# A change to a kernel

A Trainium2 kernel in Tile for eight cores. Each change is traced through the code before it is run; then its result is given, and at the end why.

## The inputs

From the reference program:

~~~python
kernel_name = 'mk_adj_preln_d1_adj_r2_b2a7dd'
_drawn_inputs = setup_float32
def setup_float32(seed: int=0):
    np.random.seed(seed)
    _w = jnp.asarray
    def _rec_inputs():
        import jax
        import jax.numpy as jnp
        _gk = jax.random.key(0)
        x = 7.22e-05 + 1 * jax.random.normal(jax.random.fold_in(_gk, 1), (4096, 512), jnp.float32)
        _a = jax.random.bernoulli(jax.random.fold_in(_gk, 2), 0.00195312, (4096, 4096))
        _a = jnp.logical_or(_a, jnp.swapaxes(_a, -1, -2))
        _a = jnp.logical_or(_a, jnp.eye(4096, dtype=bool))
        _af = _a.astype(jnp.float32)
        adj = _af
        return (x, adj)
    x, adj = _rec_inputs()
    def _L0_gnn_setup():
        import jax, jax.numpy as jnp
        import numpy as np
        N = 4096
        D = 512
        key = jax.random.key(0)
        ks = jax.random.split(key, 13)
        w_scale = 1.0 / np.sqrt(D)
        inp = {'query': jax.random.normal(ks[0], (N, D), dtype=jnp.float32), 'key': jax.random.normal(ks[1], (N, D), dtype=jnp.float32), 'value': jax.random.normal(ks[2], (N, D), dtype=jnp.float32), 'adj_matrix': jax.random.randint(ks[3], (N, N), 0, 2).astype(jnp.float32), 'Wq': jax.random.normal(ks[4], (D, D), dtype=jnp.float32) * w_scale, 'bq': jax.random.normal(ks[5], (D,), dtype=jnp.float32) * 0.01, 'Wk': jax.random.normal(ks[6], (D, D), dtype=jnp.float32) * w_scale, 'bk': jax.random.normal(ks[7], (D,), dtype=jnp.float32) * 0.01, 'Wv': jax.random.normal(ks[8], (D, D), dtype=jnp.float32) * w_scale, 'bv': jax.random.normal(ks[9], (D,), dtype=jnp.float32) * 0.01, 'Wm': jax.random.normal(ks[10], (D, D), dtype=jnp.float32) * w_scale, 'bm': jax.random.normal(ks[11], (D,), dtype=jnp.float32) * 0.01}
        return inp
    _L0_gnn_all = _L0_gnn_setup()
    _L0_gnn_in = {k: v for k, v in _L0_gnn_all.items() if k in ('key', 'value', 'Wq', 'bq', 'Wk', 'bk', 'Wv', 'bv', 'Wm', 'bm')}
    del _L0_gnn_all
    return {'x': x, 'adj': adj, 'L0_gnn_key': _L0_gnn_in['key'], 'L0_gnn_value': _L0_gnn_in['value'], 'L0_gnn_Wq': _L0_gnn_in['Wq'], 'L0_gnn_bq': _L0_gnn_in['bq'], 'L0_gnn_Wk': _L0_gnn_in['Wk'], 'L0_gnn_bk': _L0_gnn_in['bk'], 'L0_gnn_Wv': _L0_gnn_in['Wv'], 'L0_gnn_bv': _L0_gnn_in['bv'], 'L0_gnn_Wm': _L0_gnn_in['Wm'], 'L0_gnn_bm': _L0_gnn_in['bm']}
def setup_float32(seed=0):
    import zlib
    import numpy as np
    out = dict(_drawn_inputs(seed))
    spreads = {}
    factors = {'L0_gnn_bq': 64.0, 'L0_gnn_bk': 64.0, 'L0_gnn_bv': 6.089, 'L0_gnn_bm': 5.69}
    for name, (base, spread) in spreads.items():
        noise = np.random.default_rng([zlib.crc32(name.encode()), seed]).standard_normal(out[name].shape)
        drawn = base * np.exp(spread * noise) if base else spread * noise
        out[name] = jnp.asarray(drawn.astype(out[name].dtype))
    for name, factor in factors.items():
        out[name] = (out[name] * factor).astype(out[name].dtype)
    return out
def setup_inputs():
    return {k: jnp.asarray(v).astype(jnp.bfloat16) for k, v in setup_float32(0).items()}
~~~

## The kernel

This version passes the check below.

~~~python
from contextlib import ExitStack
import concourse.bass as bass
from concourse import mybir
from concourse.libnrt import PhysicalAddress, get_dma_mask_from_physical, logical_to_physical_core_id
from concourse.masks import make_identity
BF = mybir.dt.bfloat16
F32 = mybir.dt.float32
ACT = mybir.ActivationFunctionType
ALU = mybir.AluOpType
AX = mybir.AxisListType
N, D, P, R = 4096, 512, 128, 8
ROWS = N // R
NT = ROWS // P
DC = D // P
MC = N // P
OC = D // R
MW = 1024
NEG = -1e9
SCALE = 1.0 / 64.0 / NEG
THR = 1e-5 / 1e9
EPS = 1e-5
def input_shard_spec():
    rows = ("core_a", "core_b", "hbm")
    return {"x": (rows, None), "adj": (rows, None), "L0_gnn_Wm": (rows, None), "L0_gnn_bm": (rows,)}
def kernel(tc, ins, outs):
    nc = tc.nc
    x, adj = ins["x"], ins["adj"]
    key, value = ins["L0_gnn_key"], ins["L0_gnn_value"]
    Wq, Wk, Wv, Wm = (ins["L0_gnn_W" + c] for c in "qkvm")
    bq, bk, bv, bm = (ins["L0_gnn_b" + c] for c in "qkvm")
    out = outs[0]
    groups = [list(range(R))]
    with (
        tc.sbuf_pool(name="const", bufs=1) as cp,
        tc.sbuf_pool(name="small", bufs=2) as sp,
        tc.sbuf_pool(name="hp", bufs=4) as hp,
        tc.psum_pool(name="ps_s", bufs=2) as ps_s,
        tc.psum_pool(name="ps_u", bufs=2) as ps_u,
        ExitStack() as stage,
    ):
        ps_m = stage.enter_context(tc.psum_pool(name="ps_m", bufs=2))
        xs = cp.tile([P, NT, D], BF, name="xs")
        wqk = cp.tile([P, 2, DC, D], BF, name="wqk")
        wq, wk = wqk[:, 0], wqk[:, 1]
        wv = cp.tile([P, DC, D], BF, name="wv")
        wmT = cp.tile([P, DC, OC], BF, name="wmT")
        keyT = cp.tile([P, DC, N], BF, name="keyT")
        adjs = cp.tile([P, NT, N], BF, name="adjs")
        vals = cp.tile([P, MC, D], BF, name="vals")
        bcol = cp.tile([P, 3, DC], BF, name="bcol")
        bm_row = cp.tile([1, OC], BF, name="bm_row")
        tbs = [cp.tile([P, N], F32, name=f"tb{t}") for t in range(NT)]
        order = tc.manual_schedule(
            engines={
                mybir.EngineType.PE, mybir.EngineType.DVE, mybir.EngineType.Activation, mybir.EngineType.SP
            }
        )
        order.__enter__()
        warm = cp.tile([P, D], BF, name="warm")
        nc.vector.memset(warm[:], 0.0)
        brow = cp.tile([3 * DC, P], BF, name="brow")
        def load_x(t, n=1):
            nc.sync.dma_start(
                out=xs[:, t : t + n, :], in_=x[t * P : (t + n) * P, :].rearrange("(t p) d -> p t d", p=P)
            )
        def load_w(w, W, c, n, eng=nc.sync):
            eng.dma_start(out=w[:, c : c + n, :], in_=W[c * P : (c + n) * P, :].rearrange("(c p) d -> p c d", p=P))
        load_w(wq, Wq, 0, 1)
        load_w(wk, Wk, 0, 1, nc.scalar)
        load_x(0)
        load_w(wk, Wk, 1, 1, nc.scalar)
        load_w(wq, Wq, 1, 1)
        load_w(wq, Wq, 2, 2)
        load_w(wk, Wk, 2, 2)
        load_x(1)
        for i, b in enumerate((bq, bk, bv)):
            nc.gpsimd.dma_start(out=brow[i * DC : (i + 1) * DC, :], in_=b.rearrange("(c p) -> c p", p=P))
        adj_r = adj.rearrange("(t p) m -> p t m", p=P)
        def transpose_key(g):
            cols = slice(g * 512, (g + 1) * 512)
            nc.sync.dma_start_transpose(out=keyT[:, :, cols], in_=key[cols, :])
        def load_adj01(g):
            cols = slice(g * 512, (g + 1) * 512)
            nc.sync.dma_start(out=adjs[:, 0:2, cols], in_=adj_r[:, 0:2, cols])
        load_x(2, 2)
        for g in range(2):
            transpose_key(g)
            load_adj01(g)
        def load_adj(t, half, eng=nc.sync):
            cols = slice(half * 2048, half * 2048 + 2048)
            eng.dma_start(out=adjs[:, t, cols], in_=adj_r[:, t, cols])
        val_r = value.rearrange("(c p) d -> p c d", p=P)
        def load_value(g, eng=nc.sync, n=4):
            eng.dma_start(out=vals[:, g * 2 : g * 2 + n, :], in_=val_r[:, g * 2 : g * 2 + n, :])
        ident = cp.tile([P, P], BF, name="ident")
        make_identity(nc, ident[:])
        nc.gpsimd.dma_start(out=bm_row[:], in_=bm[None, :])
        ones = cp.tile([1, P], BF, name="ones")
        nc.gpsimd.memset(ones[:], 1.0)
        epst = cp.tile([P, 1], F32, name="epst")
        nc.vector.memset(epst[:], EPS)
        hT = cp.tile([P, DC, 2 * P], BF, name="hT")
        mv = cp.tile([P, NT, 2], F32, name="mv")
        rstd = cp.tile([P, NT], F32, name="rstd")
        nmr = cp.tile([P, NT], F32, name="nmr")
        sts = [None] * NT
        def stats_part(t, g, n, of):
            if g == 0:
                sts[t] = hp.tile([P, of, 6], F32, name="st")
            for i in range(g, g + n):
                nc.vector.bn_stats(out=sts[t][:, i, :], in_=xs[:, t, i * D // of : (i + 1) * D // of])
        def deviation(t):
            nc.vector.bn_aggr(out=mv[:, t, :], in_=sts[t][:])
        def root(t):
            tt = slice(t, t + 1)
            nc.scalar.activation(out=rstd[:, tt], in_=mv[:, t, 1:2], func=ACT.Sqrt, bias=epst[:], scale=1.0)
        hs = [None] * 2
        h23 = cp.tile([P, 2, D], BF, name="h23")
        hT23 = cp.tile([P, 2, DC, P], BF, name="hT23")
        def invert(t):
            tt = slice(t, t + 1)
            nc.vector.reciprocal(out=rstd[:, tt], in_=rstd[:, tt])
        def normalize(t):
            tt = slice(t, t + 1)
            if t >= 2:
                nc.vector.scalar_tensor_tensor(
                    out=nmr[:, tt], in0=mv[:, t, 0:1], scalar=-1.0, in1=rstd[:, tt], op0=ALU.mult, op1=ALU.mult
                )
                nc.scalar.activation(
                    out=h23[:, t - 2, :], in_=xs[:, t, :], func=ACT.Relu, bias=nmr[:, tt], scale=rstd[:, tt]
                )
                return
            hs[t] = hp.tile([P, D], BF, name="h")
            nc.vector.tensor_scalar(
                out=hs[t][:], in0=xs[:, t, :], scalar1=mv[:, t, 0:1], scalar2=rstd[:, tt],
                op0=ALU.subtract, op1=ALU.mult,
            )
        def transpose_h(t):
            pt = ps_s.tile([P, DC, P], BF, name="pt", tag="ps")
            for c in range(DC):
                nc.tensor.transpose(pt[:, c, :], hs[t][:, c * P : (c + 1) * P], ident[:])
            tt = slice(t * P, (t + 1) * P)
            if t == 0:
                nc.scalar.activation(out=hT[:, :, tt], in_=pt[:], func=ACT.Relu)
            else:
                nc.vector.tensor_scalar(out=hT[:, :, tt], in0=pt[:], scalar1=0.0, scalar2=None, op0=ALU.max)
        pw = ps_s.tile([P, D], F32, name="pw", tag="ps")
        def keep_warm(n, w=D):
            for _ in range(n):
                nc.tensor.matmul(pw[:, 0:w], warm[:, 0:P], warm[:, 0:w], start=True, stop=True)
        m1 = cp.tile([P, DC, D], BF, name="m1")
        bcols = cp.tile([P, 2 * DC + 1], F32, name="bcols")
        w1 = cp.tile([P, DC], BF, name="w1")
        bqb = cp.tile([P, DC, P], BF, name="bqb")
        qT = cp.tile([P, DC, ROWS], BF, name="qT")
        crow = cp.tile([P, NT], F32, name="crow")
        pm = [None] * DC
        def m1_part(f, cs):
            if cs[0] == 0:
                pm[f] = (ps_u if f < 2 else ps_m).tile([P, D], F32, name="pm", tag="pu" if f < 2 else "m")
            for c in cs:
                nc.tensor.matmul(
                    pm[f][:], wq[:, c, f * P : (f + 1) * P], wk[:, c, :], start=c == 0, stop=c == DC - 1
                )
        def m1_evac(f):
            (nc.vector.tensor_copy if f == 1 else nc.scalar.copy)(out=m1[:, f, :], in_=pm[f][:])
        def bias_columns():
            pb = ps_s.tile([P, 2 * DC + 1], F32, name="pb", tag="ps")
            for w, b, k in ((wk, 0, 0), (wq, 1, DC)):
                for i in range(DC):
                    for c in range(DC):
                        nc.tensor.matmul(
                            pb[:, k + i : k + i + 1], w[:, c, i * P : (i + 1) * P], bcol[:, b, c : c + 1],
                            start=c == 0, stop=c == DC - 1,
                        )
            for c in range(DC):
                nc.tensor.matmul(
                    pb[:, 2 * DC :], bqb[:, c, :], bcol[:, 1, c : c + 1], start=c == 0, stop=c == DC - 1
                )
            nc.vector.tensor_scalar(out=bcols[:], in0=pb[:], scalar1=SCALE, scalar2=None, op0=ALU.mult)
            nc.vector.tensor_copy(out=w1[:], in_=pb[:, DC : 2 * DC])
        def project_q(t):
            tt = slice(t * P, (t + 1) * P)
            pq = (ps_u if t < 2 else ps_m).tile([P, DC, P], F32, name="pq", tag="pu" if t < 2 else "m")
            for i in range(DC):
                for c in range(DC):
                    nc.tensor.matmul(
                        pq[:, i, :], m1[:, c, i * P : (i + 1) * P], hT[:, c, tt] if t < 2 else hT23[:, t - 2, c, :],
                        start=c == 0, stop=c == DC - 1,
                    )
            nd = DC if t < 2 else 2
            nc.vector.scalar_tensor_tensor(
                out=qT[:, 0:nd, tt], in0=pq[:, 0:nd, :], scalar=SCALE,
                in1=bcols[:, 0:nd].unsqueeze(2).to_broadcast([P, nd, P]), op0=ALU.mult, op1=ALU.add,
            )
            for i in range(nd, DC):
                nc.scalar.activation(
                    out=qT[:, i, tt], in_=pq[:, i, :], func=ACT.Identity, bias=bcols[:, i : i + 1], scale=SCALE
                )
        def row_const(t):
            tt = slice(t * P, (t + 1) * P)
            pc = (ps_m if t < 2 else ps_u).tile([P, 1], F32, name="pc", tag="m" if t < 2 else "pu")
            for c in range(DC):
                nc.tensor.matmul(
                    pc[:], hT[:, c, tt] if t < 2 else hT23[:, t - 2, c, :], w1[:, c : c + 1],
                    start=c == 0, stop=c == DC - 1,
                )
            nc.vector.tensor_scalar(
                out=crow[:, t : t + 1], in0=pc[:], scalar1=SCALE, scalar2=bcols[:, 2 * DC : 2 * DC + 1],
                op0=ALU.mult, op1=ALU.add,
            )
        keep_warm(5)
        keep_warm(1, 256)
        stats_part(0, 0, 1, 1)
        deviation(0)
        root(0)
        invert(0)
        normalize(0)
        for f in range(DC):
            m1_part(f, (0,))
        for f in range(DC):
            m1_part(f, (1,))
        transpose_h(0)
        pbt = ps_s.tile([P, 3 * DC], BF, name="pbt", tag="ps")
        nc.tensor.transpose(pbt[:], brow[:], ident[0 : 3 * DC, 0 : 3 * DC])
        nc.vector.tensor_copy(out=bcol[:].rearrange("p a b -> p (a b)"), in_=pbt[:])
        nc.gpsimd.tensor_copy(out=bqb[:], in_=bcol[:, 0, :].unsqueeze(2).to_broadcast([P, DC, P]))
        stats_part(1, 0, 1, 1)
        deviation(1)
        m1_part(0, (2, 3))
        m1_evac(0)
        root(1)
        m1_part(1, (2, 3))
        m1_evac(1)
        invert(1)
        normalize(1)
        m1_part(2, (2, 3))
        m1_evac(2)
        m1_part(3, (2, 3))
        m1_evac(3)
        stats_part(2, 0, 1, 1)
        deviation(2)
        bias_columns()
        transpose_h(1)
        root(2)
        stats_part(3, 0, 1, 1)
        deviation(3)
        invert(2)
        root(3)
        normalize(2)
        project_q(0)
        invert(3)
        normalize(3)
        project_q(1)
        row_const(0)
        row_const(1)
        bvb = cp.tile([P, DC, P], BF, name="bvb")
        nc.gpsimd.tensor_copy(out=bvb[:], in_=bcol[:, 2, :].unsqueeze(2).to_broadcast([P, DC, P]))
        sm = cp.tile([P, NT, 2], F32, name="sm")
        rs = cp.tile([P, NT], F32, name="rs")
        mx = cp.tile([P, NT, 4], F32, name="mx")
        def magnitude(t, g):
            cols = slice(g * MW, (g + 1) * MW)
            nc.scalar.activation(out=adjs[:, t, cols], in_=tbs[t][:, cols], func=ACT.Abs)
        def scores(t, m0, w=MW, pool=ps_s, mag=True):
            if w < MW and m0 % MW == 0:
                head[t] = ps_s.tile([P, MW], F32, name="ps", tag="ps")
            off = m0 % MW
            ps = head[t][:, off : off + w] if w < MW else pool.tile([P, w], F32, name="ps", tag="ps")
            for s in range(0, w, 512):
                for c in range(DC):
                    nc.tensor.matmul(
                        ps[:, s : s + 512], qT[:, c, t * P : (t + 1) * P], keyT[:, c, m0 + s : m0 + s + 512],
                        start=c == 0, stop=c == DC - 1,
                    )
            cols = slice(m0, m0 + w)
            nc.vector.scalar_tensor_tensor(
                out=tbs[t][:, cols], in0=ps[:], scalar=crow[:, t : t + 1], in1=adjs[:, t, cols],
                op0=ALU.add, op1=ALU.mult,
            )
            if w == MW and mag:
                magnitude(t, m0 // MW)
        def flag(t, g):
            f = adjs[:, t, g * MW : (g + 1) * MW]
            nc.vector.tensor_scalar(out=f, in0=f, scalar1=THR, scalar2=None, op0=ALU.is_lt)
        def fill(t, g):
            cols = slice(g * MW, (g + 1) * MW)
            tb = tbs[t][:, cols]
            nc.vector.tensor_tensor_reduce(
                out=tb, in0=adjs[:, t, cols], in1=tb, op0=ALU.add, op1=ALU.max,
                scale=NEG, scalar=-3e38, accum_out=mx[:, t, g : g + 1],
            )
        pT = [tb[:].bitcast(BF)[:, 0:N].rearrange("p (c n) -> p c n", n=P) for tb in tbs]
        nms = [None] * NT
        def row_max(t):
            nms[t] = sp.tile([P, 1], F32, name="nm")
            nc.vector.tensor_reduce(out=nms[t][:], in_=mx[:, t, :], axis=AX.X, op=ALU.max, negate=True)
        def softmax_half(t, k):
            if k == 0 and nms[t] is None:
                row_max(t)
            cols = slice(k * (N // 2), (k + 1) * (N // 2))
            nc.scalar.activation(
                out=adjs[:, t, cols], in_=tbs[t][:, cols], func=ACT.Exp, bias=nms[t][:], scale=1.0,
                accum_out=sm[:, t, k : k + 1],
            )
            nc.sync.dma_start_transpose(
                out=pT[t][:, k * (MC // 2) : (k + 1) * (MC // 2), :], in_=adjs[:, t, cols]
            )
        def softmax(t):
            softmax_half(t, 0)
            softmax_half(t, 1)
        def row_scale(t):
            tt = slice(t, t + 1)
            nc.vector.tensor_tensor(out=rs[:, tt], in0=sm[:, t, 0:1], in1=sm[:, t, 1:2], op=ALU.add)
            nc.vector.reciprocal(out=rs[:, tt], in_=rs[:, tt])
        m2 = wqk[:].rearrange("p a c d -> p (a c d)")[:, 0 : R * (DC + 1) * OC].rearrange(
            "p (r c f) -> p r c f", r=R, f=OC
        )
        m2_mine = cp.tile([P, DC + 1, OC], BF, name="m2_mine")
        def combine_out():
            p2 = ps_u.tile([P, DC + 1, OC], F32, name="p2", tag="pu")
            for i in range(DC + 1):
                for c in range(DC):
                    lhsT = wv[:, c, i * P : (i + 1) * P] if i < DC else bvb[:, c, :]
                    nc.tensor.matmul(
                        p2[:, i, :], lhsT, wmT[:, c, :], start=c == 0, stop=i < DC and c == DC - 1
                    )
            nc.tensor.matmul(p2[:, DC, :], ones[:], bm_row[:], start=False, stop=True)
            nc.scalar.copy(out=m2_mine[:], in_=p2[:])
            with tc.collective(replica_groups=groups, shared_outs=[m2], sems=1) as cc:
                inc = cc.remote_dma_broadcast_einops(
                    m2.rearrange("p r c f -> p r (c f)"), m2_mine[:].rearrange("p c f -> p (c f)"),
                    remote_sem=cc.sems[0], repeat="R p f -> S p R f",
                )
                cc.wait_inc(cc.sems[0], inc, acquire=[m2])
        head = [None] * 2
        scores(0, 0, 512)
        transpose_key(2)
        load_adj01(2)
        nc.sync.dma_start_transpose(
            out=hT23[:].rearrange("p t c n -> p (t c) n"), in_=h23[:].rearrange("p t d -> p (t d)")
        )
        for g in range(3, 6):
            transpose_key(g)
            load_adj01(g)
        transpose_key(6)
        nc.sync.dma_start(out=adjs[:, 2, 0:MW], in_=adj_r[:, 2, 0:MW])
        transpose_key(7)
        load_adj01(6)
        load_adj01(7)
        nc.sync.dma_start_transpose(out=wmT[:], in_=Wm[:, :])
        nc.sync.dma_start(out=wv[:], in_=Wv.rearrange("(c p) d -> p c d", p=P))
        nc.sync.dma_start(out=adjs[:, 2, MW : 2 * MW], in_=adj_r[:, 2, MW : 2 * MW])
        load_value(0)
        load_value(2)
        scores(1, 0, 512)
        nc.scalar.activation(out=warm[:, 0:1], in_=epst[:], func=ACT.Exp)
        scores(0, 512, 512)
        scores(1, 512, 512)
        magnitude(0, 0)
        magnitude(1, 0)
        scores(0, 1024, 512)
        scores(1, 1024, 512)
        flag(0, 0)
        project_q(2)
        row_const(2)
        flag(1, 0)
        fill(0, 0)
        project_q(3)
        row_const(3)
        scores(0, 1536, 512)
        magnitude(0, 1)
        scores(1, 1536, 512)
        magnitude(1, 1)
        fill(1, 0)
        flag(0, 1)
        fill(0, 1)
        stage.close()
        ps_x = stage.enter_context(tc.psum_pool(name="ps_x", bufs=1))
        scores(0, 2048)
        flag(1, 1)
        scores(1, 2048, pool=ps_x, mag=False)
        magnitude(1, 2)
        flag(0, 2)
        fill(0, 2)
        scores(2, 0, mag=False)
        scores(0, 3072)
        scores(1, 3072, pool=ps_x, mag=False)
        flag(0, 3)
        fill(0, 3)
        row_max(0)
        fill(1, 1)
        combine_out()
        load_adj(2, 1, nc.scalar)
        softmax_half(0, 0)
        load_value(4)
        magnitude(1, 3)
        load_adj(3, 0, nc.scalar)
        flag(1, 2)
        softmax_half(0, 1)
        load_value(6)
        load_adj(3, 1)
        xb = tbs[0][:, N // 2 :].rearrange("p (t d) -> p t d", d=D)
        def out_bias(t):
            nc.vector.tensor_tensor(
                out=xb[:, t, :].rearrange("p (r f) -> p r f", f=OC),
                in0=xs[:, t, :].rearrange("p (r f) -> p r f", f=OC), in1=m2[:, :, DC, :], op=ALU.add,
            )
        pus = [None] * NT
        def pv(t, k):
            if k == 0:
                pus[t] = ps_u.tile([P, D], F32, name="pu", tag="pu")
            for c in range(k * 8, k * 8 + 8):
                nc.tensor.matmul(pus[t][:], pT[t][:, c, :], vals[:, c, :], start=c == 0, stop=c == MC - 1)
        us, uTs = [None] * NT, [None] * NT
        def u_evac(t):
            us[t] = sp.tile([P, D], BF, name="u")
            nc.scalar.activation(out=us[t][:], in_=pus[t][:], func=ACT.Copy, scale=rs[:, t : t + 1])
        def u_transpose(t):
            uTs[t] = sp.tile([P, DC, P], BF, name="uT")
            nc.sync.dma_start_transpose(out=uTs[t][:], in_=us[t][:])
        dst = out.rearrange("(r t p) f -> t p r f", r=R, t=NT)
        o = wv
        def project_out(t):
            po = ps_m.tile([P, D], F32, name="po", tag="m")
            for c in range(DC):
                nc.tensor.matmul(po[:], uTs[t][:, c, :], m2[:, :, c, :], start=c == 0, stop=c == DC - 1)
            if t == 0:
                nc.vector.tensor_tensor(out=o[:, t, :], in0=po[:], in1=xb[:, t, :], op=ALU.add)
            else:
                finish(t, po, slice(0, D))
        puT = {}
        def pvT(t, d, parts=(0, 1)):
            if 0 in parts:
                pool, tag = (ps_m, "m") if (t, d) in ((1, 1), (1, 2)) else (ps_u, "pu")
                puT[t, d] = pool.tile([P, P], F32, name="put", tag=tag)
            pu = puT[t, d]
            for c in range(parts[0] * MC // 2, (parts[-1] + 1) * MC // 2):
                nc.tensor.matmul(
                    pu[:], vals[:, c, d * P : (d + 1) * P], pT[t][:, c, :], start=c == 0, stop=c == MC - 1
                )
            if 1 not in parts:
                return
            if d == 0:
                uTs[t] = sp.tile([P, DC, P], BF, name="uT")
            copy = nc.vector.tensor_copy if (t == 1 and d > 0) or (t == NT - 1 and d == DC - 1) else nc.scalar.copy
            copy(out=uTs[t][:, d, :], in_=pu[:])
        def finish(t, po, cols):
            nc.vector.scalar_tensor_tensor(
                out=o[:, t, cols], in0=po[:], scalar=rs[:, t : t + 1], in1=xb[:, t, cols],
                op0=ALU.mult, op1=ALU.add,
            )
        H = D // 2
        pos = [None] * 2
        def project_last(c):
            for k in range(2):
                if c == 0:
                    pos[k] = ps_s.tile([P, H], F32, name="poh", tag="ps")
                nc.tensor.matmul(
                    pos[k][:], uTs[3][:, c, :], m2[:, k * R // 2 : (k + 1) * R // 2, c, :],
                    start=c == 0, stop=c == DC - 1,
                )
                if c == DC - 1:
                    finish(3, pos[k], slice(k * H, (k + 1) * H))
        load_value(8)
        load_value(10)
        magnitude(2, 0)
        scores(2, 1024)
        fill(1, 2)
        scores(2, 2048)
        flag(1, 3)
        fill(1, 3)
        softmax_half(1, 0)
        load_value(12)
        load_value(14)
        softmax_half(1, 1)
        row_scale(0)
        scores(2, 3072, pool=ps_x)
        stage.close()
        ps_m = stage.enter_context(tc.psum_pool(name="ps_n", bufs=2))
        scores(3, 0)
        flag(2, 0)
        fill(2, 0)
        flag(2, 1)
        fill(2, 1)
        scores(3, 1024)
        flag(2, 2)
        fill(2, 2)
        pv(0, 0)
        flag(2, 3)
        fill(2, 3)
        softmax(2)
        scores(3, 2048)
        pv(0, 1)
        flag(3, 0)
        fill(3, 0)
        scores(3, 3072)
        flag(3, 1)
        fill(3, 1)
        pv(0, 2)
        pvT(1, 0, (0,))
        pvT(1, 1, (0,))
        pv(0, 3)
        flag(3, 2)
        fill(3, 2)
        flag(3, 3)
        fill(3, 3)
        u_evac(0)
        u_transpose(0)
        pvT(1, 2, (0,))
        pvT(1, 0, (1,))
        softmax(3)
        pvT(1, 1, (1,))
        row_scale(1)
        for t in range(NT):
            out_bias(t)
        pvT(1, 2, (1,))
        pvT(1, 3)
        project_out(0)
        row_scale(2)
        pvT(2, 0)
        project_out(1)
        pvT(2, 1)
        pvT(2, 2)
        pvT(2, 3)
        row_scale(3)
        pvT(3, 0)
        project_out(2)
        pvT(3, 1)
        project_last(0)
        pvT(3, 2)
        pvT(3, 3)
        project_last(1)
        project_last(2)
        project_last(3)
        order.__exit__(None, None, None)
        every = keyT[:].rearrange("p t (r f) -> p t r f", r=R)
        pieces = [(t, slice(0, P), slice(0, D)) for t in range(NT - 1)] + [
            (NT - 1, slice(h * 64, h * 64 + 64), slice(k * H, (k + 1) * H)) for k in range(2) for h in range(2)
        ]
        with tc.collective(replica_groups=groups, shared_outs=[keyT[:]], sems=len(pieces)) as cc:
            for arm in tc.SwitchCoreId([mybir.EngineType.Pool, mybir.EngineType.SP], n=256):
                rank = arm.logical % R
                ranks = [
                    logical_to_physical_core_id(arm.logical - rank + r, arm.node_id_4 & 1, trn_type="TRN2")
                    for r in range(R)
                ]
                root = PhysicalAddress.from_phys(ranks[0])
                if rank == 0:
                    total = sum(get_dma_mask_from_physical(r, ranks[0]).bit_count() for r in ranks[1:])
                    cc.wait_entry_barrier(synchronizes=[])
                    for i, (sem, (t, rows, cols)) in enumerate(zip(cc.sems, pieces)):
                        if i in (1, 2, 3):
                            own = slice(0, 2) if i == 1 else slice(i, i + 1)
                            nc.sync.dma_start(out=dst[own, :, 0, :].rearrange("t p f -> p t f"), in_=o[:, own, :])
                        cc.wait_inc(sem, total, acquire=[every[rows, t, 1:, cols]])
                        nc.sync.dma_start(out=dst[t][rows, 1:, cols], in_=every[rows, t, 1:, cols])
                    continue
                for sem, (t, rows, cols) in zip(cc.sems, pieces):
                    cc.remote_dma(
                        every[rows, t, rank, cols], o[rows, t, cols], remote_sem=sem, pid=root.pnc,
                        routing_id=root.rid, dma_engine_mask=get_dma_mask_from_physical(ranks[rank], ranks[0]),
                    )
~~~

## The check

Each version is built for the chip and then run in the instruction-level simulator with its race detector on. The run must end, and the outputs must be finite and agree with the reference within bounds. A version can fail by a data race, a semaphore race, a deadlock, NaN or inf, wrong values, a read of memory that it has not written, or a refusal by the build. The simulator fills memory that was never written with NaN and refuses most reads of bytes that still belong to an earlier tile. Tile gives a tile its slot at its first write; tiles of one tag take their slots in the order in which the code first writes them, while other ready work may be reordered; a deadlock over slots is found when the kernel is built.

## Change 1, to the kernel above

~~~diff
--- before.py
+++ after.py
@@ -97,8 +97,11 @@
         nc.gpsimd.dma_start(out=bm_row[:], in_=bm[None, :])
         ones = cp.tile([1, P], BF, name="ones")
         nc.gpsimd.memset(ones[:], 1.0)
+        mhalf = cp.tile([P, 1], F32, name="mhalf")
+        nc.gpsimd.memset(mhalf[:], -0.5)
         epst = cp.tile([P, 1], F32, name="epst")
         nc.vector.memset(epst[:], EPS)
+        nc.scalar.activation(out=warm[:, 0:1], in_=epst[:], func=ACT.Exp)
         hT = cp.tile([P, DC, 2 * P], BF, name="hT")
         mv = cp.tile([P, NT, 2], F32, name="mv")
         rstd = cp.tile([P, NT], F32, name="rstd")
@@ -113,19 +116,17 @@
             nc.vector.bn_aggr(out=mv[:, t, :], in_=sts[t][:])
         def root(t):
             tt = slice(t, t + 1)
-            nc.scalar.activation(out=rstd[:, tt], in_=mv[:, t, 1:2], func=ACT.Sqrt, bias=epst[:], scale=1.0)
+            nc.gpsimd.tensor_scalar(out=rstd[:, tt], in0=mv[:, t, 1:2], scalar1=EPS, scalar2=None, op0=ALU.add)
+            nc.gpsimd.tensor_tensor(out=rstd[:, tt], in0=rstd[:, tt], in1=mhalf[:], op=ALU.pow)
+            if t >= 2:
+                nc.gpsimd.tensor_scalar(out=nmr[:, tt], in0=mv[:, t, 0:1], scalar1=-1.0, scalar2=None, op0=ALU.mult)
+                nc.gpsimd.tensor_tensor(out=nmr[:, tt], in0=nmr[:, tt], in1=rstd[:, tt], op=ALU.mult)
         hs = [None] * 2
         h23 = cp.tile([P, 2, D], BF, name="h23")
         hT23 = cp.tile([P, 2, DC, P], BF, name="hT23")
-        def invert(t):
-            tt = slice(t, t + 1)
-            nc.vector.reciprocal(out=rstd[:, tt], in_=rstd[:, tt])
         def normalize(t):
             tt = slice(t, t + 1)
             if t >= 2:
-                nc.vector.scalar_tensor_tensor(
-                    out=nmr[:, tt], in0=mv[:, t, 0:1], scalar=-1.0, in1=rstd[:, tt], op0=ALU.mult, op1=ALU.mult
-                )
                 nc.scalar.activation(
                     out=h23[:, t - 2, :], in_=xs[:, t, :], func=ACT.Relu, bias=nmr[:, tt], scale=rstd[:, tt]
                 )
@@ -214,7 +215,6 @@
         stats_part(0, 0, 1, 1)
         deviation(0)
         root(0)
-        invert(0)
         normalize(0)
         for f in range(DC):
             m1_part(f, (0,))
@@ -232,7 +232,6 @@
         root(1)
         m1_part(1, (2, 3))
         m1_evac(1)
-        invert(1)
         normalize(1)
         m1_part(2, (2, 3))
         m1_evac(2)
@@ -240,16 +239,14 @@
         m1_evac(3)
         stats_part(2, 0, 1, 1)
         deviation(2)
+        root(2)
         bias_columns()
+        stats_part(3, 0, 1, 1)
         transpose_h(1)
-        root(2)
-        stats_part(3, 0, 1, 1)
         deviation(3)
-        invert(2)
         root(3)
         normalize(2)
         project_q(0)
-        invert(3)
         normalize(3)
         project_q(1)
         row_const(0)
@@ -354,7 +351,6 @@
         load_value(0)
         load_value(2)
         scores(1, 0, 512)
-        nc.scalar.activation(out=warm[:, 0:1], in_=epst[:], func=ACT.Exp)
         scores(0, 512, 512)
         scores(1, 512, 512)
         magnitude(0, 0)
~~~

### Trace

1. The diff, in order.
 - Hunk 1 adds `mhalf`, a [P,1] F32 tile in `cp`, filled with -0.5 on GpSimd, and places the Exp ACTIVATE into `warm[:, 0:1]` just after the `epst` memset.
 - Hunk 2 rewrites `root(t)` as two GpSimd instructions on `rstd[:, tt]`, plus two on `nmr[:, tt]` for t >= 2; it removes `invert` and the DVE write of `nmr` in `normalize`.
 - Hunks 3 and 4 drop the calls `invert(0)` and `invert(1)`.
 - Hunk 5 moves `root(2)` before `bias_columns()` and `stats_part(3, 0, 1, 1)` before `transpose_h(1)`, and drops `invert(2)` and `invert(3)`.
 - Hunk 6 removes the Exp into `warm` after `scores(1, 0, 512)`.

2. Space for `mhalf`, per partition, in bytes.
 - Large `cp` tiles: xs 4096, wqk 8192, wv 4096, wmT 512, keyT 32768, adjs 32768, vals 32768, four tbs 65536. Sum 180736.
 - Further `cp` tiles: warm 1024, brow, ident and ones 768, hT 2048, h23 and hT23 4096, m1 4096, bqb and bvb 2048, qT 4096, m2_mine 640. Running sum 199552.
 - `hp`: four `h` of 1024 and four `st` of 24 padded to 32, 4224 in all. `sp`: two `u` and two `uT` of 1024, two `nm` of 32, 4160 in all. Running sum 207936.
 - Small tiles padded to 32: bcol 32, bm_row 128, epst 32, mv 32, rstd 32, nmr 32, bcols 64, w1 32, crow 32, sm 32, rs 32, mx 64. That is 544, so 208480; with `mhalf` 208512.
 - About 208 KiB is usable. Roughly 4,300 remain, and the growth is 32.

3. The early Exp. It reads `epst`, written one line above by `nc.vector.memset(epst[:], EPS)`, and writes `warm[:, 0:1]`, whose memset came earlier on DVE. Both edges are visible to Tile as RAW and WAW. The ACT queue ahead of it holds only the issue of two `wk` loads, so nothing it needs lies later on ACT.

4. Does the changed `warm` alter a result? `keep_warm(5)` now reads a column holding exp(1e-5), about 1, with zeros elsewhere. The products go to `pw`, which no printed instruction reads, and its next slot user begins with its own start matmul or transpose. The values are finite. The matmuls now wait on the Exp instead of the Exp waiting on them; the Exp waits on no PE work, so no loop forms.

5. `root(0)` by hand. `deviation(0)` writes `mv[:, 0, :]` on DVE: mean in column 0, variance in column 1. GpSimd computes `rstd[:, 0:1] = var + 1e-5`, then `tensor_tensor(in0=rstd, in1=mhalf, op=ALU.pow)`, giving (var+eps)^-0.5. The old pair was Sqrt with bias eps and then reciprocal, which is the same quantity. With x near unit normal the variance is near 1, so the base is positive and no NaN arises. Where `normalize(0)` subtracts the mean and multiplies by `rstd`, the meaning is unchanged.

6. Is the read of `rstd` by the second Pool instruction ordered? The Trainium skill's GPSIMD page warns that consecutive Pool instructions are no barrier between the eight cores, where one reads partitions a different core wrote. Here both instructions are [P,1] from partition 0, so core k reads its own partitions; and Tile also tracks the RAW edge through `rstd`. Likewise `nmr` in place.

7. Operand legality. `rstd`, `mv`, `mhalf` and `nmr` are all F32 in SBUF, which avoids the rule against GpSimd touching PSUM. Shapes are [128,1] on each side. `mv[:, t, 1:2]` slices to [P,1]. Does GpSimd have `pow` in `tensor_tensor`? The Trainium skill does not list the ALU operations of that engine. The exponent is passed as a tensor of the same shape and dtype, an ordinary two-input form; nothing printed forbids it, though this remains the least supported instruction.

8. Who fills `mhalf`? `nc.gpsimd.memset(mhalf[:], -0.5)` precedes any `root` call. Pool is not in the `manual_schedule` set, so its instructions may be reordered, but the RAW edge on `mhalf` holds the pow back.

9. `root(2)` at its new place. `deviation(2)` is two lines before `bias_columns()`, and `root(2)` stands right after it, so `mv[:, 2, :]` is written. `nmr[:, 2:3]` gets -mean, then -mean*rstd, using the finished `rstd[:, 2:3]`. `normalize(2)` on ACT reads both as bias and scale later; the removed DVE write is thereby replaced under the same name. `nmr` is allocated above `root`.

10. `root(3)` follows `deviation(3)`, which follows `stats_part(3, 0, 1, 1)`. `sts[3]` is the fourth `st` tile in `hp` with bufs=4, so no slot reuse occurs. It reads `xs[:, 3, :]`, loaded by `load_x(2, 2)` far earlier.

11. PSUM slot order in tag `ps`: pw, pt(0), pbt, pb, pt(1), then the score heads. The moves put no new tile there, and `bias_columns` still precedes `transpose_h(1)`. The DVE chain is deviation(2), the two evacuations of pb, bn_stats(3), the max out of pt(1), deviation(3). bn_stats itself needs only a DMA, so it adds no wait on PE of its own.

12. Could the unpinned Pool engine close a cycle? It feeds `normalize(0)` on DVE, whose output feeds `transpose_h(0)` on PE. Besides the GpSimd memset of `mhalf`, `root(0)` needs only DVE work before it. `bqb` needs `bcol`, copied on DVE after `normalize(0)`; if Pool had `bqb` ahead of `root(0)`, a cycle would exist, but those instructions enter the schedule only when dependencies are ready, and `bqb` transitively follows `brow` and `ident`, plus a DVE copy that the manual order puts after `normalize(0)`. `root(0)` therefore comes first. The same holds for `root(1)`, which `bqb` does not need, and `bqb` does not need it.

13. Removal of the late Exp. Nothing reads `warm` after the keep-warm matmuls, so no wait depended on it. Abs, Relu, Copy, Identity and the softmax Exp receive table loads from the compiler as required; Sqrt is simply gone.

14. Weighing. Every moved read has its writer in front, values are mathematically the same in fp32, space fits, and PSUM order is unchanged. The riskiest new access is the DVE and ACT read of `rstd` after an unpinned Pool pow; the tracked write `nc.gpsimd.tensor_tensor(out=rstd[:, tt], ...)` closes it. The residual doubt is a builder refusal of `pow` on GpSimd. The forecast is a pass.

Verdict before the run: it passes the check (chance of passing: 87 in 100).

### Result

The version passed the check.

## Why change 1 passed

A near version was refused by the build:

~~~text
AssertionError: tensor_scalar on nc.gpsimd: op0=add and op1=pow must each be one of bypass, add, subtract, mult, max, min, is_equal, is_gt, is_ge, is_le, is_lt, the Pool engine's TENSOR_SCALAR op set (neuron-cc: NCC_IXCG966 "Instruction engine check failed (Pool)"; a bit-vector op pair is a Vector-engine-only form there, NCC_IBIR766). not_equal and the bit-vector ops run on nc.vector.tensor_scalar; divide, pow, mod and abs_max on neither engine's tensor_scalar
~~~

From that version to this one:

~~~diff
--- before.py
+++ after.py
@@ -98,4 +98,6 @@
         ones = cp.tile([1, P], BF, name="ones")
         nc.gpsimd.memset(ones[:], 1.0)
+        mhalf = cp.tile([P, 1], F32, name="mhalf")
+        nc.gpsimd.memset(mhalf[:], -0.5)
         epst = cp.tile([P, 1], F32, name="epst")
         nc.vector.memset(epst[:], EPS)
@@ -115,11 +117,9 @@
         def root(t):
             tt = slice(t, t + 1)
-            nc.gpsimd.tensor_scalar(
-                out=rstd[:, tt], in0=mv[:, t, 1:2], scalar1=EPS, scalar2=-0.5, op0=ALU.add, op1=ALU.pow
-            )
+            nc.gpsimd.tensor_scalar(out=rstd[:, tt], in0=mv[:, t, 1:2], scalar1=EPS, scalar2=None, op0=ALU.add)
+            nc.gpsimd.tensor_tensor(out=rstd[:, tt], in0=rstd[:, tt], in1=mhalf[:], op=ALU.pow)
             if t >= 2:
-                nc.gpsimd.scalar_tensor_tensor(
-                    out=nmr[:, tt], in0=mv[:, t, 0:1], scalar=-1.0, in1=rstd[:, tt], op0=ALU.mult, op1=ALU.mult
-                )
+                nc.gpsimd.tensor_scalar(out=nmr[:, tt], in0=mv[:, t, 0:1], scalar1=-1.0, scalar2=None, op0=ALU.mult)
+                nc.gpsimd.tensor_tensor(out=nmr[:, tt], in0=nmr[:, tt], in1=rstd[:, tt], op=ALU.mult)
         hs = [None] * 2
         h23 = cp.tile([P, 2, D], BF, name="h23")
~~~

The riskiest line is the power in `root`, because the builder allows GpSimd's `tensor_scalar` only a fixed set of operations. The near version fused it: `nc.gpsimd.tensor_scalar(... scalar1=EPS, scalar2=-0.5, op0=ALU.add, op1=ALU.pow)`. The message refuses exactly that pair and lists what Pool's `tensor_scalar` may use, from bypass and add to is_lt; it adds that pow runs on neither engine's `tensor_scalar`.

This version leaves only `op0=ALU.add` in the `tensor_scalar`, which is in the list, and moves the power to `nc.gpsimd.tensor_tensor(out=rstd[:, tt], in0=rstd[:, tt], in1=mhalf[:], op=ALU.pow)`. The exponent becomes a tensor, filled by `nc.gpsimd.memset(mhalf[:], -0.5)` before any `root`. The build accepted that form. The rule comes from the message.

The near version's `nc.gpsimd.scalar_tensor_tensor` was also split, into a mult `tensor_scalar` and a mult `tensor_tensor`. The message does not speak of it, so whether it alone would be refused is not run.

The values are the same quantity: (variance + EPS) to the power -0.5 replaces Sqrt and reciprocal. `nmr` is still written, under the same name, before `normalize(2)` and `normalize(3)` read it. All operands are F32 in SBUF, start at partition 0, and are tracked by Tile.

On a chip. No chip run of this version is shown, and a pass in the simulator leaves that open.

The trace in hindsight. The forecast was right. Step 7 decided it: it singled out the two-input `pow` on GpSimd as the least supported instruction. It could not close that point, so its pass rested there on a guess; the build settles it for this form. The message shows that the same power inside `tensor_scalar` would have been refused, a distinction the trace did not draw.

The space sum recounts to 208512 bytes of about 208 KiB, leaving about 4,300. The `ps` slot order and the DVE chain of step 11 match the code. The last sentence of step 12 is wrong if it means that `root(1)` also comes before `bqb`: the copy into `bcol` stands before `deviation(1)` on DVE, so `bqb` may well run first. No cycle follows, since neither needs the other.

To carry over. When arithmetic moves to GpSimd, check each ALU operation against the set of the exact instruction form, since here `pow` is refused in `tensor_scalar` but accepted by the build in `tensor_tensor` with the exponent as a tensor.
